# Token block: graph attention, top-k similarity mixing, gated FFN, routed experts

A Trainium2 kernel in raw Bass, and a series of changes to it. Each change is traced through the code, then its result is given.

The kernel keeps 1024 tokens as T = 8 tiles of 128 rows in `xr` and works on them in halves or in the three `PARTS`. PE, ACT and DVE each walk the one list `SCHEDULE` in their own instruction streams, and counted semaphores such as `xn_ready`, `xnT_copied`, `down_done` and `a2T_done` order the engines. The generator `below` finds each row's 76th largest similarity from a guessed threshold and the sixteen values under it; DVE emits it in pieces, `STEPS` in all, between other stages as `FILL` says, and its tail raises `found_ready`. PE sums kept similarity weights and their transposes into PSUM banks 6 and 7 in `kept`, and DVE adds them to `xr` in `attn`. A routed expert layer then gathers normalised rows and scatters scaled results into `out`.

## The inputs

The reference program's inputs, by name, type and shape:

~~~text
x: float32 [4, 256, 256]
ctx_512: float32 [4, 256, 64]
g_xattn: float32 [2]
g_ffn: float32 [2]
L0_xattn_W0: float32 [8, 64, 32]
L0_xattn_a_self0: float32 [8, 32]
L0_xattn_a_neigh0: float32 [8, 32]
L0_xattn_b0: float32 [8, 32]
L0_xattn_W1: float32 [8, 256, 32]
L0_xattn_a_self1: float32 [8, 32]
L0_xattn_a_neigh1: float32 [8, 32]
L0_xattn_b1: float32 [8, 32]
L0_ffn_gate_w: float32 [704, 256]
L0_ffn_up_w: float32 [704, 256]
L0_ffn_down_w: float32 [256, 704]
L0_ffn_gate_s: float32 [704]
L0_ffn_up_s: float32 [704]
L0_ffn_down_s: float32 [256]
L1_xattn_Wq: float32 [64, 64]
L1_xattn_Wk: float32 [64, 64]
L1_xattn_gamma_raw: float32 []
L1_ffn_gate_w: float32 [8, 256]
L1_ffn_w1: float32 [8, 512, 256]
L1_ffn_w2: float32 [8, 256, 512]
L1_ffn_w3: float32 [8, 512, 256]
~~~

## The kernel

This version passes the check below. Parts that the changes do not touch are left out, as marked.

~~~python
from contextlib import ExitStack
import concourse.bass as bass
from concourse import mybir
F32, I32, U32, BF16 = mybir.dt.float32, mybir.dt.int32, mybir.dt.uint32, mybir.dt.bfloat16
ALU = mybir.AluOpType
ACT = mybir.ActivationFunctionType
AX = mybir.AxisListType
P = 128
B, N, C = 4, 256, 256
T = B * N // P
D = 64
H, FO = 8, 32
WX = H * FO + 2 * H
INTER = 704
IT = -(-INTER // P)
E, F = 8, 512
TOPK = max(1, int(N * 0.3))
ROUNDS = -(-TOPK // 8)
GUESS, AIM, SLOPES = 0.524, TOPK - 9, (100.0, 140.0)
HUGE = 2.0 ** 100
SLOTS = 2 * B * N
NB = SLOTS // P + E - 1
NL = NB + 2
PAIRS_MIN, PAIRS_MAX = SLOTS // P // 2, (NB - 1) // 2
PAD = 4096
HT = T // 2
HN = HT * P
EPS = 1e-5
BIG = 1e10
LEAD, ULPS, LOGIT = 2e4, 2.0 ** -21, 2000.0
def rows(ap):
    n = 1
    for s in ap.shape:
        n *= s
    flat = ap if len(ap.shape) == 1 else ap.rearrange("a b -> (a b)")
    return flat.rearrange("(a n) -> a n", a=1).to_broadcast([P, n])
def build(nc, x_in, ctx_in, ctxT_in, g_xattn, g_ffn, gamma, w0_in, w0T_in, b0_in, w1_in, w1T_in, a_in, b1_in,
          gw_in, uw_in, dw_in, gs_in, us_in, ds_in, wq_in, wk_in, rg_in, e1_in, e3_in, e2_in,
          out, force_general=False):
    xn3_dram = nc.dram_tensor("xn3_rows", [B * N, C], F32, kind="Internal").ap()
    ctx = ExitStack()
    with ctx:
        def sb(name, shape, dt=F32):
            return ctx.enter_context(nc.sbuf_tensor(name, shape, dt))
        def sem(name):
            return ctx.enter_context(nc.semaphore(name))
        PS = ctx.enter_context(nc.psum_tensor("PS", [P, 8, 512], F32))
        ident = sb("ident", [P, P])
        ones = sb("ones", [P, P])
        before = sb("before", [P, P])
        iota_p = sb("iota_p", [P, P])
        iota_e = sb("iota_e", [P, E])
        iota_q = sb("iota_q", [P, E])
        iota_b = sb("iota_b", [P, NL])
        token = sb("token", [P, 2, 2 * T])
        nhalf = sb("nhalf", [P, HT])
        x = sb("x", [P, T, C])
        ctx_s = sb("ctx_s", [P, T, D])
        ctxT = sb("ctxT", [D, B * N])
        w0x = sb("w0x", [D, WX])
        w1x = sb("w1x", [P, 2, WX])
        b0 = sb("b0", [P, 2])
# ... lines 63 to 102 left out
        work = sb("work", [P, 2, N])
        a2 = sb("a2", [P, T, N])
        row_stat = sb("row_stat", [P, T, 6])
        row_mv = sb("row_mv", [P, T, 2])
        row_dev = sb("row_dev", [P, T])
        half_power = sb("half_power", [P, T])
        guess = sb("guess", [P, T])
        bar = sb("bar", [P, 4, T])
        signs = sb("signs", [P, T])
# ... lines 112 to 141 left out
        O = sb("O", [P, 2, T, E])
# ... lines 143 to 167 left out
        RH = sb("RH", [P, 6, 2 * T, NL], BF16)
# ... lines 169 to 247 left out
        rows_stored = sem("rows_stored")
        out_stored = sem("out_stored")
        scores_done = sem("scores_done")
        scores_read = sem("scores_read")
# ... lines 252 to 261 left out
        list_ready = sem("list_ready")
        coef_ready = sem("coef_ready")
        gidx_set = sem("gidx_set")
        gathered = [sem(f"gathered{q}") for q in range(2)]
        xgT_done = sem("xgT_done")
        xgT_copied = sem("xgT_copied")
        up1_done = sem("up1_done")
        up3_done = sem("up3_done")
        silu_tanh = sem("silu_tanh")
        w_ready = sem("w_ready")
        gated = sem("gated")
        hhT_done = sem("hhT_done")
        hhT_copied = sem("hhT_copied")
        y_done = sem("y_done")
        y_scaled = sem("y_scaled")
        sidx_set = sem("sidx_set")
        scattered = [sem(f"scattered{q}") for q in range(2)]
        CONSTS = 15
        BANK = (6, 4)
        WARM_UP = 12
        PARTS = ((0, HT), (HT, HT // 2), (HT + HT // 2, HT // 2))
        TURN_BANK = (6, 0, 2)
        SCHEDULE = ([("queries", 0), ("pick", 0), ("graph_hot", 0), ("pick", 1), ("graph_first", 0),
                     ("graph_hidden", 0), ("hidden_elu", 0), ("sims", 0), ("graph_hot", 1), ("spread", 0),
                     ("logits", 0),
                     ("scales", 0), ("graph_first", 1), ("count", 0), ("graph_feat", 0), ("move", 1),
                     ("graph_hidden", 1), ("hidden_elu", 1), ("count", 1), ("graph_out", 0),
                     ("graph_feat", 1), ("graph_elu", 0), ("move", 2), ("graph_out", 1),
                     ("sigmoids", 0),
                     ("graph_check", 0), ("norm_ffn", 0), ("turn_ffn", 0), ("graph_elu", 1)]
                    + [("ffn_up", 0, 0), ("graph_check", 1), ("norm_ffn", 1), ("ffn_up", 0, 1), ("ffn_up", 0, 2),
                       ("turn_ffn", 1), ("ffn_up", 0, 3), ("ffn_up", 0, 4), ("ffn_up", 0, 5), ("lost", 0),
                       ("keep", 0), ("keep", 1)]
                    + [("ffn_down", 0), ("attn_stats", 0), ("ffn_up", 1, 0), ("kept", 0), ("attn", 0),
                       ("moe_stats", 0), ("ffn_up", 1, 1), ("norm_moe", 0), ("ffn_up", 1, 2), ("turn_moe", 0),
                       ("ffn_up", 1, 3), ("router", 0), ("ffn_up", 1, 4), ("choices", 0), ("ffn_up", 1, 5)]
                    + [("ffn_down", 1), ("attn_stats", 1), ("kept", 1), ("ffn_down", 2), ("attn_stats", 2), ("attn", 1),
                       ("moe_stats", 1), ("attn", 2), ("moe_stats", 2), ("norm_moe", 1), ("turn_moe", 1),
                       ("norm_moe", 2), ("turn_moe", 2), ("router", 1), ("router", 2), ("choices", 1),
                       ("choices", 2)])
        order = lambda names: {stage: n for n, stage in enumerate(s for s in SCHEDULE if s[0] in names)}
        LN = order(("pick", "norm_ffn", "attn_stats", "moe_stats"))
        XT = order(("turn_ffn", "turn_moe"))
        HEAD_STEPS = 12
        PRE_STEPS, MID_STEPS, POST_STEPS = 3, 7, 5
        BATCH_STEPS = PRE_STEPS + MID_STEPS + POST_STEPS + 2 * H * HEAD_STEPS
        def pairs_in_use(engine):
            engine.wait_ge(blocks_ready, 1)
            return engine.value_load(blocks[0:1, 1:2], min_val=PAIRS_MIN, max_val=PAIRS_MAX)
        block = ctx.enter_context(nc.Block())
        @block.sync
        def _(sp):
            xv = x_in.rearrange("(t p) c -> p t c", p=P)
            sp.dma_start(x[:, 0:HT, :], xv[:, 0:HT, :]).then_inc(x_loaded[0], 16)
            sp.dma_start(ctxT[:, :], ctxT_in).then_inc(qk_loaded, 16)
            sp.dma_start(ctx_s[:, :, :], ctx_in.rearrange("(t p) d -> p t d", p=P)).then_inc(ctx_loaded, 16)
            sp.dma_start(w0x[:, 0:H * FO], w0_in).then_inc(gat_loaded, 16)
            sp.dma_start(w1x[:, :, 0:H * FO], w1_in.rearrange("(k p) n -> p k n", p=P)).then_inc(gat_loaded, 16)
            sp.dma_start(b0[:, :], b0_in).then_inc(gat_loaded, 16)
            sp.dma_start(b1[:, :], rows(b1_in)).then_inc(gat_loaded, 16)
            sp.dma_start(x[:, HT:T, :], xv[:, HT:T, :]).then_inc(x_loaded[1], 16)
            full = INTER // P
            for w, src in ((gw, gw_in), (uw, uw_in)):
                sp.dma_start(w[:, :, :], src.rearrange("(k p) n -> p k n", p=P)).then_inc(ffn_loaded, 16)
            for v, src in ((gs, gs_in), (us, us_in)):
                sp.dma_start(v[:, :], src).then_inc(ffn_loaded, 16)
            sp.dma_start(dw[:, 0:full, :], dw_in[0:full * P, :].rearrange("(k p) n -> p k n", p=P))\
              .then_inc(ffn_loaded, 16)
            sp.dma_start(dw[0:INTER - full * P, full, :], dw_in[full * P:INTER, :]).then_inc(ffn_loaded, 16)
            sp.dma_start(dsr[:, :], rows(ds_in)).then_inc(ffn_loaded, 16)
            sp.dma_start(rg[:, :, :], rg_in.rearrange("(k p) n -> p k n", p=P)).then_inc(router_loaded, 16)
            def load_expert(e):
                for w, src in ((e1, e1_in), (e3, e3_in), (e2, e2_in)):
                    sp.dma_start(w[:, e * 1024:(e + 1) * 1024], src[e]).then_inc(experts_loaded, 16)
            for e in range(2):
                load_expert(e)
            sp.wait_ge(graph_over, 2)
            for e in (2, 3, 4, 7):
                load_expert(e)
            for p, (t, n) in enumerate(PARTS):
                if p == 1:
                    sp.wait_ge(down_done, len(PARTS))
                    load_expert(5)
                    load_expert(6)
                sp.wait_ge(x3_ready, p + 1)
                sp.dma_start(out.rearrange("(t p) c -> p t c", p=P)[:, t:t + n, :],
                             xr[:, t:t + n, :]).then_inc(out_stored, 16)
                sp.wait_ge(xn_ready, XT["turn_moe", p] + 1)
                sp.dma_start(xn3_dram.rearrange("(t p) c -> p t c", p=P)[:, t:t + n, :],
                             xn[:, t % HT:t % HT + n, :]).then_inc(rows_stored, 16)
            sp.wait_ge(out_stored, 16 * len(PARTS))
            sp.wait_ge(rows_stored, 16 * len(PARTS))
        @block.gpsimd
        def _(pool):
            done = [0]
            def own(ins):
                done[0] += 1
                ins.then_inc(pool_done, 1)
                pool.wait_ge(pool_done, done[0])
            pool.memset(ones[:, :], 1.0).then_inc(consts, 1)
            pool.memset(nhalf[:, :], -0.5).then_inc(consts, 1)
            pool.memset(one8[:, :], 1.0).then_inc(consts, 1)
            own(pool.memset(ident[:, :], 0.0))
            pool.affine_select(out=ident[:, :], in_=ident[:, :], compare_op=ALU.not_equal, fill=1.0,
                               base=0, pattern=[[-1, P]], channel_multiplier=1).then_inc(consts, 1)
            own(pool.memset(before[:, :], 1.0))
            pool.affine_select(out=before[:, :], in_=before[:, :], compare_op=ALU.is_gt, fill=0.0,
                               base=0, pattern=[[1, P]], channel_multiplier=-1).then_inc(consts, 1)
# ... lines 370 to 381 left out
            pool.wait_ge(consts, CONSTS)
            for (name, i), n in LN.items():
                if (name, i) == ("norm_ffn", 0):
                    pool.wait_ge(row_var_ready, 1)
                    pool.tensor_tensor(row_dev[:, :], row_mv[:, :, 1], half_power[:, :], ALU.pow)\
                        .then_inc(row_dev_ready, 1)
                first, tiles = (PARTS[i][0] % HT, PARTS[i][1]) if name in ("attn_stats", "moe_stats") else (0, HT)
                pool.wait_ge(var_ready, n + 1)
                pool.tensor_tensor(rstd[:, first:first + tiles], veps[:, first:first + tiles],
                                   nhalf[:, 0:tiles], ALU.pow).then_inc(rstd_ready, 1)
            def gather(j, q):
                pool.tensor_copy(gidx[q][:, :], idsu[:, bass.ds(j, 1)]).then_inc(gidx_set, 1)
                pool.wait_ge(gidx_set, j + 1)
                pool.sem_inc(pool_passed)
                pool.indirect_dma_start(
                    out=xg[q], out_offset=None, in_=xn3_dram,
                    in_offset=bass.IndirectOffsetOnAxis(ap=gidx[q][:, 0:1], axis=0),
                    bounds_check=bound, oob_is_err=False).then_inc(gathered[q], 16)
            def scatter(j, q):
# ... lines 401 to 404 left out
                pool.indirect_dma_start(
                    out=out, out_offset=bass.IndirectOffsetOnAxis(ap=sidx[q][:, 0:1], axis=0),
                    in_=yv[q], in_offset=None,
                    bounds_check=bound, oob_is_err=False, compute_op=ALU.add).then_inc(scattered[q], 16)
            bound = pool.to_reg(B * N - 1)
            pool.wait_ge(list_ready, 1)
            pool.wait_ge(rows_stored, 16 * len(PARTS))
            pool.wait_ge(out_stored, 16 * len(PARTS))
            gather(0, 0)
            gather(1, 1)
# ... lines 415 to 439 left out
        def _(act):
# ... lines 441 to 452 left out
            def queries(h):
                for q in range(2):
                    act.wait_ge(qk_done, q + 1)
                    act.activation(th[0:D, q, :], PS[0:D, q, :], copy).then_inc(qk_copied, 1)
                for q in range(2):
                    act.wait_ge(qk_done, q + 3)
                    act.activation(hT[0:D, q, :], PS[0:D, 2 + q, :], copy).then_inc(qk_copied, 1)
            def sims(h):
                for q in range(4):
                    act.wait_ge(sim_done, q + 1)
                    act.activation(sim[:, 2 * q:2 * q + 2, :], PS[:, q, :].rearrange("p (a n) -> p a n", a=2),
                                   copy, scale=1.0 / 16.0).then_inc(sim_copied, 1)
# ... lines 465 to 472 left out
            def count(n):
                act.wait_ge(guess_ready, n + 1)
                for t in range(T):
                    ins = act.activation(a2[:, t, :], sim[:, t, :], ACT.Sign, bias=bar[:, n, t:t + 1],
                                         accum_out=signs[:, t:t + 1])
                ins.then_inc(row_counted, 1)
            def sigmoids(h):
                act.wait_ge(row_counted, 2)
                act.activation(a2[:, :, :], sim[:, :, :], ACT.Tanh, scale=0.5).then_inc(act_done, 1)
                act.wait_ge(act_done, 1)
                act.activation(a2[:, :, :], a2[:, :, :], copy, bias=1.0).then_inc(sig_ready, 1)
            def graph_hot(h):
                for b in range(2):
                    act.wait_ge(hotT_done, 2 * h + b + 1)
                    act.activation(hotT[h][:, b, :, :], PS[:, BANK[h] + b, :].rearrange("p (m n) -> p m n", m=2),
                                   copy).then_inc(hotT_copied, 1)
            def graph_first(h):
                act.wait_ge(g0_done, h + 1)
                act.activation(g0T[h][:, :], PS[0:D, BANK[h], :], copy).then_inc(g0_copied, 1)
            def graph_hidden(h):
                act.wait_ge(gat_loaded, 16 * 4)
                act.wait_ge(h0_done, h + 1)
                for k in range(2):
                    ins = act.activation(z[h][:, k * HN:(k + 1) * HN], PS[:, BANK[h] + k, :], ACT.Exp, bias=b0[:, k:k + 1])
                ins.then_inc(h0_exp, 1)
            def graph_feat(h):
                for i in range(HT):
                    act.wait_ge(feat_done, HT * h + i + 1)
                    act.activation(feat[h][:, i, :], PS[:, BANK[h] + i % 2, 0:WX], copy).then_inc(feat_copied, 1)
            def graph_out(h):
                act.wait_ge(out1_done, h + 1)
                act.activation(z[h][:, :], PS[:, BANK[h]:BANK[h] + 2, :].rearrange("p b n -> p (b n)"), ACT.Exp).then_inc(out1_exp, 1)
            def general_path(h):
# ... lines 506 to 517 left out
                act.wait_ge(sem_g, 1 + 2 * BATCH_STEPS)
            def graph_check(h):
                act.wait_ge(flag_ready, h + 1)
                r = act.value_load(flag[0:1, h:h + 1], min_val=0, max_val=1)
                with act.If(r):
                    general_path(h)
            def turn_ffn(h):
                act.wait_ge(xnT_done, XT["turn_ffn", h] + 1)
                act.activation(xnT[:, h, :, :], PS[:, 6:8, :], copy).then_inc(xnT_copied, 1)
            def turn_moe(p):
                t, n = PARTS[p]
                bank, at = TURN_BANK[p], (t % HT) * P
                act.wait_ge(xnT_done, XT["turn_moe", p] + 1)
                act.wait_ge(ffn_u_done, IT * (t // HT + 1))
                act.activation(xnT[:, t // HT, :, at:at + n * P], PS[:, bank:bank + 2, 0:n * P], copy)\
                   .then_inc(xnT_copied, 1)
            def ffn_up(h, it):
                n = h * IT + it
                M = min(P, INTER - it * P)
# ... lines 537 to 553 left out
            def copy_xgT(j, q):
                act.wait_ge(xgT_done, j + 1)
                act.activation(xgT[q], PS[:, 4, q * 256:(q + 1) * 256].rearrange("p (k n) -> p k n", k=2),
                               copy).then_inc(xgT_copied, 1)
            def silu(j, q):
                act.wait_ge(up1_done, j + 1)
                act.activation(th[:, q, :], PS[:, q, :], ACT.Tanh, scale=0.5).then_inc(silu_tanh, 1)
            def copy_hhT(j, q):
                act.wait_ge(hhT_done, j + 1)
                act.activation(hhT[q], PS[:, 5, :], copy).then_inc(hhT_copied, 1)
            def scale_y(j, q):
                act.wait_ge(y_done, j + 1)
                act.wait_ge(coef_ready, 1)
                act.activation(yv[q], PS[:, 6 + q, 0:C], copy,
                               scale=coef[:, bass.ds(j, 1)]).then_inc(y_scaled, 1)
# ... lines 569 to 592 left out
        def _(dve):
            done = [0]
            def own(ins):
                done[0] += 1
                ins.then_inc(dve_done, 1)
                dve.wait_ge(dve_done, done[0])
            def mark(ins):
                done[0] += 1
                ins.then_inc(dve_done, 1)
                return done[0]
            def after(n):
                dve.wait_ge(dve_done, n)
            def stats(src, tiles=HT, at=0):
                for i in range(tiles):
                    ins = dve.bn_stats(stat[:, at + i, :], src[:, i, :])
                own(ins)
                for i in range(tiles):
                    ins = dve.bn_aggr(mv[:, at + i, :], stat[:, at + i, :])
                own(ins)
                dve.tensor_scalar(veps[:, at:at + tiles], mv[:, at:at + tiles, 1], EPS, None, ALU.add)\
                   .then_inc(var_ready, 1)
            def deviations(n):
                search(FILL.get(("deviation", n), 0))
                dve.wait_ge(rstd_ready, n + 1)
            FILL = {("norm_ffn", 0): 2, ("graph_elu", 1): 1, ("norm_ffn", 1): 1, ("ffn_up", 0, 0): 1,
                    ("ffn_up", 0, 1): 1, ("ffn_up", 0, 2): 1, ("ffn_up", 0, 3): 1, ("ffn_up", 0, 4): 9}
            def half(t, h):
                return t[:, h * HT:(h + 1) * HT, :]
            def spread(h):
                dve.wait_ge(sim_copied, 4)
                for t in range(T):
                    ins = dve.bn_stats(row_stat[:, t, :], sim[:, t, :])
                own(ins)
                for t in range(T):
                    ins = dve.bn_aggr(row_mv[:, t, :], row_stat[:, t, :])
                ins.then_inc(row_var_ready, 1)
                dve.wait_ge(row_dev_ready, 1)
                own(dve.scalar_tensor_tensor(out=guess[:, :], in0=row_dev[:, :], scalar=-GUESS, in1=row_mv[:, :, 0],
                                             op0=ALU.mult, op1=ALU.subtract))
                dve.tensor_copy(bar[:, 0, :], guess[:, :]).then_inc(guess_ready, 1)
            def move(n):
                dve.wait_ge(row_counted, n)
                own(dve.tensor_scalar(step[:, :], signs[:, :], 0.5 / SLOPES[n - 1],
                                      (N / 2 - AIM) / SLOPES[n - 1], ALU.mult, ALU.add))
                own(dve.tensor_tensor(step[:, :], step[:, :], row_dev[:, :], ALU.mult))
                own(dve.tensor_tensor(guess[:, :], guess[:, :], step[:, :], ALU.subtract))
                dve.tensor_copy(bar[:, n, :], guess[:, :]).then_inc(guess_ready, 1)
            def below():
                own(dve.tensor_scalar(guess[:, :], guess[:, :], -1.0, None, ALU.mult))
                for t in range(0, T, 2):
                    pair = ((0, t), (1, t + 1))
                    for q, i in pair:
                        ins = dve.tensor_scalar(work[:, q, :], sim[:, i, :], guess[:, i:i + 1], 0.0, ALU.is_ge, ALU.add,
                                                accum_out=above[:, i:i + 1])
                        n = mark(ins)
                    after(n)
                    for q, i in pair:
                        n = mark(dve.scalar_tensor_tensor(out=work[:, q, :], in0=work[:, q, :], scalar=-HUGE,
                                                          in1=sim[:, i, :], op0=ALU.mult, op1=ALU.add))
                    yield
                    after(n)
                    for q, i in pair:
                        n = mark(dve.max(out=top16[:, i, 0:8], in_=work[:, q, :]))
                    after(n)
                    for q, i in pair:
                        n = mark(dve.match_replace(out=work[:, q, :], in_to_replace=top16[:, i, 0:8],
                                                   in_values=work[:, q, :], imm_value=-HUGE))
                    yield
                    after(n)
                    for q, i in pair:
                        n = mark(dve.max(out=top16[:, i, 8:16], in_=work[:, q, :]))
                    after(n)
                own(dve.tensor_scalar(above[:, :], above[:, :], -1.0, float(TOPK - 1), ALU.mult, ALU.add))
                own(dve.tensor_tensor(which[:, :, :], iota_16[:, :].unsqueeze(1).to_broadcast([P, T, 16]),
                                      above[:, :].unsqueeze(2).to_broadcast([P, T, 16]), ALU.is_equal))
                own(dve.tensor_reduce(found[:, 0, :], which[:, :, :], AX.X, ALU.add))
                own(dve.tensor_tensor(which[:, :, :], which[:, :, :], top16[:, :, :], ALU.mult))
                own(dve.tensor_reduce(bar[:, 3, :], which[:, :, :], AX.X, ALU.add))
                own(dve.tensor_reduce(found[:, 1, 0:1], found[:, 0, :], AX.X, ALU.min))
                dve.tensor_scalar(found[:, 1, 1:2], found[:, 1, 0:1], -1.0, 1.0 if not force_general else 2.0,
                                  ALU.mult, ALU.add).then_inc(found_ready, 1)
                yield
            searching = below()
            STEPS = 2 * (T // 2) + 1
            steps_done = [0]
            def search(n):
                while n and steps_done[0] < STEPS:
                    next(searching)
                    steps_done[0] += 1
                    n -= 1
            def search_in_full():
                one = 2 * ROUNDS
                for t in range(T):
                    for r in range(ROUNDS):
# ... lines 687 to 691 left out
                        if r < ROUNDS - 1:
                            dve.match_replace(out=work[:, 0, :], in_to_replace=top8[:, :], in_values=src,
                                              imm_value=-HUGE).then_inc(full_search, 1)
                    k = (TOPK - 1) % 8
                    dve.tensor_copy(bar[:, 3, t:t + 1], top8[:, k:k + 1]).then_inc(full_search, 1)
                dve.wait_ge(full_search, T * one)
            def keep(h):
# ... lines 699 to 706 left out
                for t in range(h * HT, (h + 1) * HT):
                    dve.scalar_tensor_tensor(out=a2[:, t, :], in0=sim[:, t, :], scalar=bar[:, 3, t:t + 1],
                                             in1=a2[:, t, :], op0=ALU.is_ge, op1=ALU.mult).then_inc(a2_ready, 1)
            def pick(h):
                if h == 0:
                    dve.wait_ge(consts, CONSTS)
                dve.wait_ge(x_loaded[h], 16)
                stats(half(x, h))
                deviations(LN["pick", h])
                for i in range(HT):
                    ins = dve.tensor_scalar(mask[h][:, i, :], x[:, h * HT + i, :], mv[:, i, 0:1],
# ... lines 718 to 742 left out
            def hidden_elu(h):
                dve.wait_ge(h0_exp, h + 1)
                own(dve.tensor_scalar(z[h][:, :], z[h][:, :], 1.0, 1.0, ALU.min, ALU.subtract))
                for k in range(2):
                    ins = dve.scalar_tensor_tensor(out=h0T[h][:, k, :], in0=PS[:, BANK[h] + k, :],
                                                   scalar=b0[:, k:k + 1], in1=z[h][:, k * HN:(k + 1) * HN], op0=ALU.add, op1=ALU.max)
                ins.then_inc(h0_ready, 1)
            def graph_feat(h):
# ... lines 751 to 761 left out
                dve.tensor_scalar(gmin[:, h, 1:2], gmin[:, h, 0:1], -1.0, 1.0 if not force_general else 2.0,
                                  ALU.mult, ALU.add).then_inc(good_ready, 1)
            def graph_elu(h):
                dve.wait_ge(out1_exp, h + 1)
                own(dve.tensor_scalar(z[h][:, :], z[h][:, :], 1.0, 1.0, ALU.min, ALU.subtract))
                own(dve.tensor_tensor(z[h][:, :], PS[:, BANK[h]:BANK[h] + 2, :].rearrange("p b n -> p (b n)"),
                                      z[h][:, :], ALU.max))
            def add_graph(h):
                xh = half(xr, h).rearrange("p t c -> p (t c)")
                dve.scalar_tensor_tensor(out=xh, in0=z[h][:, :], scalar=tg[:, 0:1], in1=xh,
                                         op0=ALU.mult, op1=ALU.add).then_inc(graph_over, 1)
                dve.wait_ge(graph_over, h + 1)
            def general_path(h):
                g = general[h]
                dve.memset(gnm[:, :], 0.0).then_inc(g, 1)
                def step(at, ins):
                    ins.then_inc(g, 1)
                def heads(start, at, b):
# ... lines 780 to 845 left out
                dve.wait_ge(g, 1 + 2 * BATCH_STEPS)
            def graph_check(h):
                dve.wait_ge(bad_counted, h + 1)
                dve.tensor_scalar(flag[:, h:h + 1], PS[:, 3, 0:1], 1.0, None, ALU.min).then_inc(flag_ready, 1)
# ... lines 850 to 854 left out
            def normalise(t, tiles):
                for i in range(t % HT, t % HT + tiles):
                    ins = dve.tensor_scalar(xn[:, i, :], xr[:, t - t % HT + i, :], mv[:, i, 0:1], rstd[:, i:i + 1],
                                            ALU.subtract, ALU.mult)
                return ins
            def norm_ffn(h):
                if h == 1:
                    dve.wait_ge(xnT_done, 1)
                stats(half(xr, h))
                deviations(LN["norm_ffn", h])
                normalise(h * HT, HT).then_inc(xn_ready, 1)
            def ffn_up(h, it):
                n = h * IT + it
                M = min(P, INTER - it * P)
                dve.wait_ge(ffn_tanh, n + 1)
                own(dve.scalar_tensor_tensor(out=wbuf[0:M, n % 2, :], in0=th[0:M, n % 2, :], scalar=1.0,
                                             in1=PS[0:M, n % 2, :], op0=ALU.add, op1=ALU.mult))
                dve.wait_ge(ffn_u_done, n + 1)
                if h == 1:
                    dve.wait_ge(down_done, 1)
                dve.scalar_tensor_tensor(out=hT[0:M, it, :], in0=wbuf[0:M, n % 2, :], scalar=cgu[0:M, it:it + 1],
                                         in1=PS[0:M, 2 + n % 2, :], op0=ALU.mult, op1=ALU.mult)\
                   .then_inc(ffn_h_ready, 1)
            def ffn_down(p):
                t, n = PARTS[p]
                bank = 4 + (t % HT) // 2
                y = z[t // HT][:, 0:n * C]
                xp = xr[:, t:t + n, :].rearrange("p t c -> p (t c)")
                dve.wait_ge(down_done, p + 1)
                dve.tensor_tensor(y.rearrange("p (t c) -> p t c", t=n),
                                  PS[:, bank:bank + n // 2, :].rearrange("p b (t c) -> p (b t) c", t=2),
                                  dsr[:, :].unsqueeze(1).to_broadcast([P, n, C]), ALU.mult).then_inc(down_read, 1)
                dve.wait_ge(down_read, p + 1)
                own(dve.tensor_tensor(xp, xp, y, ALU.add))
            def attn_stats(p):
                t, n = PARTS[p]
                stats(xr[:, t:t + n, :], n, t % HT)
            def attn(p):
                t, n = PARTS[p]
                deviations(LN["attn_stats", p])
                cols = slice(t % HT, t % HT + n)
                own(dve.tensor_scalar(rs[:, 0, 0:n], rstd[:, cols], cc[:, 2:3], None, ALU.mult))
                dve.scalar_tensor_tensor(out=rs[:, 1, 0:n], in0=mv[:, cols, 0], scalar=-1.0, in1=rs[:, 0, 0:n],
                                         op0=ALU.mult, op1=ALU.mult)
                own(dve.tensor_scalar(rs[:, 2, 0:n], rs[:, 0, 0:n], 1.0, None, ALU.add))
                for i in range(n):
                    ins = dve.tensor_scalar(xr[:, t + i, :], xr[:, t + i, :], rs[:, 2, i:i + 1],
                                            rs[:, 1, i:i + 1], ALU.mult, ALU.add)
                own(ins)
                dve.wait_ge(a2T_done, t // HT + 1)
                xp = xr[:, t:t + n, :].rearrange("p t c -> p (t c)")
                bank = 6 + (t % HT) // 2
                dve.scalar_tensor_tensor(out=xp, in0=PS[:, bank:bank + n // 2, :].rearrange("p b c -> p (b c)"),
                                         scalar=cc[:, 3:4], in1=xp, op0=ALU.mult, op1=ALU.add)\
                   .then_inc(x3_ready, 1)
                dve.wait_ge(x3_ready, p + 1)
            def moe_stats(p):
                t, n = PARTS[p]
                stats(xr[:, t:t + n, :], n, t % HT)
            def norm_moe(p):
                t, n = PARTS[p]
                if p == 0:
                    dve.wait_ge(xnT_done, XT["turn_ffn", 1] + 1)
                else:
                    dve.wait_ge(rows_stored, 16)
                    dve.wait_ge(xnT_done, XT["turn_moe", 0] + 1)
                deviations(LN["moe_stats", p])
                normalise(t, n).then_inc(xn_ready, 1)
            def choices(p):
                t0, n = PARTS[p]
                dve.wait_ge(scores_done, p + 1)
                dve.tensor_copy(sc[:, t0:t0 + n, :], PS[:, TURN_BANK[p], 0:n * E].rearrange("p (t e) -> p t e", t=n))\
# ... lines 927 to 933 left out
                own(ins)
            steps = dict(pick=pick, spread=spread, move=move, keep=keep, scales=scales, hidden_elu=hidden_elu, graph_feat=graph_feat,
                         graph_elu=graph_elu, graph_check=graph_check, norm_ffn=norm_ffn, ffn_up=ffn_up,
                         ffn_down=ffn_down, attn_stats=attn_stats, attn=attn, moe_stats=moe_stats, norm_moe=norm_moe,
                         choices=choices)
            for stage in SCHEDULE:
                name, *at = stage
                if name in steps:
                    steps[name](*at)
                search(FILL.get(stage, 0))
            own(dve.tensor_copy(idxf[:, :, :], ix8[:, :, 0:2]))
            by_choice = lambda ap: ap.rearrange("p t k -> p k t").unsqueeze(3).to_broadcast([P, 2, T, E])
            flat4 = lambda a: a[:, :, :, :].rearrange("p k t e -> p (k t e)")
            both = lambda a: a.unsqueeze(1).to_broadcast([P, 2, T, E])
# ... lines 948 to 1031 left out
            for n in range(1, 3):
                ins = dve.tensor_tensor(coef[:, :], coef[:, :], PS[:, 7, n * NL:(n + 1) * NL], ALU.add)
                if n == 1:
                    own(ins)
            ins.then_inc(coef_ready, 1)
            def gate(j, me):
                dve.wait_ge(silu_tanh, j + 1)
                dve.scalar_tensor_tensor(out=wbuf[:, me, :], in0=th[:, me, :], scalar=1.0, in1=PS[:, me, :],
                                         op0=ALU.add, op1=ALU.mult).then_inc(w_ready, 1)
                dve.wait_ge(w_ready, j + 1)
                dve.wait_ge(up3_done, j + 1)
                dve.tensor_tensor(hh[me], wbuf[:, me, :], PS[:, 2 + me, :], ALU.mult).then_inc(gated, 1)
            gate(0, 0)
            def pair(i, first=False):
                for q in range(2):
                    j = i * 2 + (1 + q)
                    if q or not first:
                        dve.wait_ge(hhT_done, j - 1)
                    gate(j, (q + 1) % 2)
# ... lines 1051 to 1054 left out
        def _(pe):
            def queries(h):
                pe.wait_ge(qk_loaded, 48)
                for n, w in ((0, wq), (1, wk)):
                    for q in range(2):
                        pe.matmul(PS[0:D, 2 * n + q, :], w[:, :], ctxT[:, q * 512:(q + 1) * 512],
                                  start=True, stop=True).then_inc(qk_done, 1)
# ... lines 1062 to 1101 left out
            def graph_hidden(h):
                pe.wait_ge(g0_copied, h + 1)
                pe.wait_ge(gat_loaded, 16 * 4)
                for k in range(2):
                    mm = pe.matmul(PS[:, BANK[h] + k, :], w0x[:, k * P:(k + 1) * P], g0T[h][:, :], start=True, stop=True)
                mm.then_inc(h0_done, 1)
# ... lines 1108 to 1127 left out
            def general_path(h):
# ... lines 1129 to 1170 left out
                pe.wait_ge(g, 1 + 2 * BATCH_STEPS)
            def graph_check(h):
                pe.wait_ge(good_ready, h + 1)
                pe.wait_ge(sim_copied, 4)
# ... lines 1175 to 1179 left out
                with pe.If(r):
                    general_path(h)
            def turn_tokens(n, bank, at, tiles):
                pe.wait_ge(xn_ready, n + 1)
                for i in range(tiles):
                    for k in range(2):
                        mm = pe.transpose(PS[:, bank + k, i * P:(i + 1) * P], xn[:, at + i, k * P:(k + 1) * P],
                                          ident[:, :])
                mm.then_inc(xnT_done, 1)
            def turn_ffn(h):
                turn_tokens(XT["turn_ffn", h], 6, 0, HT)
                if h == 0:
                    pe.wait_ge(ffn_loaded, 16 * 7)
            def ffn_up(h, it):
                n = h * IT + it
                M = min(P, INTER - it * P)
                if n >= 2:
                    pe.wait_ge(ffn_h_ready, n - 1)
                if it == 0:
                    pe.wait_ge(xnT_copied, XT["turn_ffn", h] + 1)
                for w, bank, ready in ((gw, n % 2, ffn_g_done), (uw, 2 + n % 2, ffn_u_done)):
                    for k in range(2):
# ... lines 1202 to 1204 left out
            def ffn_down(p):
                t, n = PARTS[p]
                pe.wait_ge(ffn_h_ready, IT * (t // HT + 1))
                if p == 1:
                    pe.wait_ge(down_read, 1)
                for i in range(t % HT, t % HT + n):
                    for it in range(IT):
                        K = min(P, INTER - it * P)
                        mm = pe.matmul(PS[:, 4 + i // 2, (i % 2) * 256:(i % 2 + 1) * 256],
                                       hT[0:K, it, i * P:(i + 1) * P], dw[0:K, it, :],
                                       start=(it == 0), stop=(it == IT - 1))
                mm.then_inc(down_done, 1)
            def lost(h):
                pe.wait_ge(xnT_copied, XT["turn_ffn", 1] + 1)
                pe.wait_ge(found_ready, 1)
                pe.matmul(PS[:, 6, 0:1], ones[:, :], found[:, 1, 1:2], start=True, stop=True).then_inc(lost_counted, 1)
            def kept(h):
                pe.wait_ge(xnT_copied, XT["turn_ffn", 1] + 1)
                if h == 1:
                    pe.wait_ge(scores_read, 1)
                pe.wait_ge(a2_ready, HT * (h + 1))
                for b in range(2):
                    pe.matmul(PS[:, 6 + b, :], ident[:, :],
                              a2[:, h * HT + 2 * b:h * HT + 2 * b + 2, :].rearrange("p t n -> p (t n)"),
                              start=True, stop=False, skip_group_check=True)
                    for m in range(2):
                        for n in range(2):
                            mm = pe.matmul(PS[:, 6 + b, m * 256 + n * P:m * 256 + (n + 1) * P],
                                           a2[:, h * HT + 2 * b + n, m * P:(m + 1) * P], ident[:, :],
                                           start=False, stop=(m == 1 and n == 1), skip_group_check=True)
                mm.then_inc(a2T_done, 1)
            def turn_moe(p):
                t, n = PARTS[p]
                turn_tokens(XT["turn_moe", p], TURN_BANK[p], t % HT, n)
            def router(p):
                t, n = PARTS[p]
                pe.wait_ge(xnT_copied, XT["turn_moe", p] + 1)
# ... lines 1242 to 1248 left out
            def open_clock_gate(n):
                for _ in range(n):
                    pe.matmul(PS[:, 7, 0:P], ones[:, :], ident[:, :], start=True, stop=True)
# ... lines 1252 to 1260 left out
            pe.wait_ge(onehots_ready, 1)
            pe.wait_ge(down_read, len(PARTS))
            Os_flat = Os[:, :, :].rearrange("p e t -> p (e t)")
            pe.matmul(PS[:, 4, 0:E * T], ones[:, :], Os_flat, start=True, stop=True).then_inc(count_done, 1)
# ... lines 1265 to 1275 left out
            def turn_x(j, q):
                for k in range(2):
                    mm = pe.transpose(PS[:, 4, q * 256 + k * P:q * 256 + (k + 1) * P], xg[q][:, k * P:(k + 1) * P],
                                      ident[:, :])
                mm.then_inc(xgT_done, 1)
            def up(w, bank, q, at, ready):
                for k in range(2):
                    mm = pe.matmul(PS[:, bank + q, :], xgT[q][:, k, :], w[:, bass.ds(at + k * F, F)],
                                   start=(k == 0), stop=(k == 1))
                mm.then_inc(ready, 1)
            def turn_h(j, q):
                pe.wait_ge(gated, j + 1)
                for k in range(4):
                    mm = pe.transpose(PS[:, 5, k * P:(k + 1) * P], hh[q][:, k * P:(k + 1) * P], ident[:, :])
                mm.then_inc(hhT_done, 1)
            def down(j, q, at):
                pe.wait_ge(hhT_copied, j + 1)
                for k in range(4):
                    mm = pe.matmul(PS[:, 6 + q, 0:C], hhT[q][:, k * P:(k + 1) * P],
                                   e2[:, bass.ds(at + k * C, C)], start=(k == 0), stop=(k == 3))
                mm.then_inc(y_done, 1)
            def expert(j):
                return pe.value_load(eoff[0:1, bass.ds(j, 1)], min_val=0, max_val=(E - 1) * 1024)
# ... lines 1299 to 1311 left out
            def pair(i, first=False):
                for q in range(2):
# ... lines 1314 to 1329 left out
                    elif q:
                        pe.wait_ge(coef_ready, 1)
                    down(j - 1, other, last)
            pair(0, first=True)
# ... lines 1334 to 1340 left out
_OUT = "out_0_dram"
def kernel(**inputs):
# ... lines 1343 to 1347 left out
    def columns(v):
        return np.concatenate([v, np.zeros(pad, v.dtype)]).reshape(IT, P).T
    def by_head(layer):
        a = np.zeros((H, FO, 2, H), i["L0_xattn_a_self0"].dtype)
        for n, name in enumerate(("self", "neigh")):
            for h in range(H):
                a[h, :, n, h] = i[f"L0_xattn_a_{name}{layer}"][h]
        return a.reshape(H * FO, 2 * H)
    def expert(w, k):
        e, n, kp = w.shape
        return w.reshape(e, n, k, P).transpose(0, 3, 2, 1).reshape(e, P, k * n)
# ... lines 1359 to 1377 left out
    args = [nc.dram_tensor(k, v.shape, mybir.dt.from_np(v.dtype), kind="ExternalInput").ap()
            for k, v in arrays.items()]
    args.append(nc.dram_tensor(_OUT, [B * N, C], F32, kind="ExternalOutput").ap())
# ... lines 1381 to 1384 left out
~~~

## The check

Each version is built for the chip and then run in the instruction-level simulator with its race detector on. The run must end, and the outputs must be finite and agree with the reference within bounds. A version can fail by a data race (a PSUM bank conflict among them), a semaphore race, a deadlock, NaN or inf, wrong values, a read of memory that it has not written, or a refusal by the build. The simulator fills memory that was never written with NaN and refuses most reads of bytes that still belong to an earlier tile.

## Change 1, to the kernel above

~~~diff
--- before.py
+++ after.py
@@ -16,7 +16,7 @@
 E, F = 8, 512
 TOPK = max(1, int(N * 0.3))
 ROUNDS = -(-TOPK // 8)
-GUESS, AIM, SLOPES = 0.524, TOPK - 9, (100.0, 140.0)
+GUESS, AIM, SLOPE = 0.524, TOPK - 8, 100.0
 HUGE = 2.0 ** 100
 SLOTS = 2 * B * N
 NB = SLOTS // P + E - 1
@@ -287,10 +287,9 @@
                      ("scales", 0), ("graph_first", 1), ("count", 0), ("graph_feat", 0), ("move", 1),
                      ("graph_hidden", 1), ("hidden_elu", 1), ("count", 1), ("graph_out", 0),
                      ("graph_feat", 1), ("graph_elu", 0), ("move", 2), ("graph_out", 1),
-                     ("sigmoids", 0),
-                     ("graph_check", 0), ("norm_ffn", 0), ("turn_ffn", 0), ("graph_elu", 1)]
+                     ("graph_check", 0), ("norm_ffn", 0), ("turn_ffn", 0), ("graph_elu", 1), ("sigmoids", 0)]
                     + [("ffn_up", 0, 0), ("graph_check", 1), ("norm_ffn", 1), ("ffn_up", 0, 1), ("ffn_up", 0, 2),
-                       ("turn_ffn", 1), ("ffn_up", 0, 3), ("ffn_up", 0, 4), ("ffn_up", 0, 5), ("lost", 0),
+                       ("turn_ffn", 1), ("ffn_up", 0, 3), ("lost", 0), ("ffn_up", 0, 4), ("ffn_up", 0, 5),
                        ("keep", 0), ("keep", 1)]
                     + [("ffn_down", 0), ("attn_stats", 0), ("ffn_up", 1, 0), ("kept", 0), ("attn", 0),
                        ("moe_stats", 0), ("ffn_up", 1, 1), ("norm_moe", 0), ("ffn_up", 1, 2), ("turn_moe", 0),
@@ -615,7 +614,7 @@
                 search(FILL.get(("deviation", n), 0))
                 dve.wait_ge(rstd_ready, n + 1)
             FILL = {("norm_ffn", 0): 2, ("graph_elu", 1): 1, ("norm_ffn", 1): 1, ("ffn_up", 0, 0): 1,
-                    ("ffn_up", 0, 1): 1, ("ffn_up", 0, 2): 1, ("ffn_up", 0, 3): 1, ("ffn_up", 0, 4): 9}
+                    ("ffn_up", 0, 1): 1, ("ffn_up", 0, 2): 1, ("ffn_up", 0, 3): 9}
             def half(t, h):
                 return t[:, h * HT:(h + 1) * HT, :]
             def spread(h):
@@ -632,8 +631,7 @@
                 dve.tensor_copy(bar[:, 0, :], guess[:, :]).then_inc(guess_ready, 1)
             def move(n):
                 dve.wait_ge(row_counted, n)
-                own(dve.tensor_scalar(step[:, :], signs[:, :], 0.5 / SLOPES[n - 1],
-                                      (N / 2 - AIM) / SLOPES[n - 1], ALU.mult, ALU.add))
+                own(dve.tensor_scalar(step[:, :], signs[:, :], 0.5 / SLOPE, (N / 2 - AIM) / SLOPE, ALU.mult, ALU.add))
                 own(dve.tensor_tensor(step[:, :], step[:, :], row_dev[:, :], ALU.mult))
                 own(dve.tensor_tensor(guess[:, :], guess[:, :], step[:, :], ALU.subtract))
                 dve.tensor_copy(bar[:, n, :], guess[:, :]).then_inc(guess_ready, 1)
~~~

The change uses one `SLOPE` and a new `AIM` in `move`, and places `sigmoids` and `lost` elsewhere in `SCHEDULE`, with `FILL` to match. Two things are to be checked: whether DVE raises `found_ready` without needing anything PE issues after `lost`, and whether the moved `guess` leaves each row's threshold within `top16` or sends the row to the full search.

`FILL` grants 2 + 1 + 1 + 1 + 1 + 1 = 7 steps through `("ffn_up", 0, 2)`; the 9 asked for after `("ffn_up", 0, 3)` are cut to two by `STEPS` = 9, and the ninth emits the tail with `found_ready`. On DVE that stands behind `ffn_up(0, 3)`, which waits for `ffn_tanh` and `ffn_u_done` at 4, the fourth FFN tile, and this tile precedes `lost` in `SCHEDULE`. `below` itself waits only on `dve_done`. ACT's moved `sigmoids` needs `row_counted` at 2, from its own earlier counts. PE parked in `lost` is therefore always released.

The sum in `signs` is twice the count above the bar minus 256, so `step` becomes (count - 68) / 100, scaled by `row_dev`. After the moves, `below` measures `above` afresh against the final `guess` and compares 75 - `above` with `iota_16`. Counts 60 to 75 pick an entry of `top16`; any other leaves `found[:, 0, :]` at 0, and `found[:, 1, 1:2]` becomes 1 for `lost` to sum. This test uses neither `SLOPE` nor `AIM`, and the diff leaves its consumer alone.

Verdict: it passes the check.

Result: the version passed the check.

## Change 2, on top of change 1

~~~diff
--- before.py
+++ after.py
@@ -876,7 +876,7 @@
             def ffn_down(p):
                 t, n = PARTS[p]
                 bank = 4 + (t % HT) // 2
-                y = z[t // HT][:, 0:n * C]
+                y = z[0][:, 0:n * C]
                 xp = xr[:, t:t + n, :].rearrange("p t c -> p (t c)")
                 dve.wait_ge(down_done, p + 1)
                 dve.tensor_tensor(y.rearrange("p (t c) -> p t c", t=n),
@@ -887,6 +887,10 @@
             def attn_stats(p):
                 t, n = PARTS[p]
                 stats(xr[:, t:t + n, :], n, t % HT)
+            def kept(h):
+                dve.wait_ge(a2T_done, h + 1)
+                own(dve.tensor_tensor(z[1][:, :], half(a2, h).rearrange("p t c -> p (t c)"),
+                                      PS[:, 6:8, :].rearrange("p b c -> p (b c)"), ALU.add))
             def attn(p):
                 t, n = PARTS[p]
                 deviations(LN["attn_stats", p])
~~~

The change makes `ffn_down` put its product in `z[0]` for every part, and defines a DVE function `kept` that adds `a2` and banks 6 and 7 into `z[1]`. Two things are to be checked: whether every earlier use of `z[0]` has finished when each `ffn_down` writes it, and whether `attn` still reads the intended sums from `PS` given `steps` and `kept`.

`graph_elu(0)` takes ACT's exponentials behind `dve.wait_ge(out1_exp, h + 1)` and ends its last write of `z[0]` in `own`. `add_graph` reads `z[h]` and then waits on `graph_over`, so its read is over when it returns. `ffn_down(0)` writes columns 0 to 1023 of `z[0]`, waits for `down_read` at 1, and adds them to `xr` inside `own`, which waits for that read to finish. `ffn_down(1)` and `ffn_down(2)` each write columns 0 to 511 after that and drain the same way, at `down_read` 2 and 3. One buffer thus serves three parts in turn.

The dict `steps` has no entry `kept`, and the loop calls a stage only under `if name in steps`. The new DVE function is never called, and `("kept", h)` stays a PE stage. `attn` still waits for `a2T_done` at `t // HT + 1` and reads banks 6 and 7, or bank 6, or bank 7. After `kept(1)`, `ffn_down(2)` uses bank 5 and `turn_moe` banks 0 to 3, so the sums stand until they are read.

Verdict: it passes the check.

Result: the version passed the check.

## Change 3, to the kernel above

~~~diff
--- before.py
+++ after.py
@@ -288,14 +288,15 @@
                      ("graph_hidden", 1), ("hidden_elu", 1), ("count", 1), ("graph_out", 0),
                      ("graph_feat", 1), ("graph_elu", 0), ("move", 2), ("graph_out", 1),
                      ("sigmoids", 0),
-                     ("graph_check", 0), ("norm_ffn", 0), ("turn_ffn", 0), ("graph_elu", 1)]
-                    + [("ffn_up", 0, 0), ("graph_check", 1), ("norm_ffn", 1), ("ffn_up", 0, 1), ("ffn_up", 0, 2),
-                       ("turn_ffn", 1), ("ffn_up", 0, 3), ("ffn_up", 0, 4), ("ffn_up", 0, 5), ("lost", 0),
+                     ("graph_check", 0), ("norm_ffn", 0), ("turn_ffn", 0), ("graph_elu", 1), ("graph_check", 1)]
+                    + [("ffn_up", 0, 0), ("ffn_up", 0, 1), ("norm_ffn", 1), ("ffn_up", 0, 2),
+                       ("ffn_up", 0, 3), ("ffn_up", 0, 4), ("turn_ffn", 1), ("ffn_up", 0, 5), ("lost", 0),
                        ("keep", 0), ("keep", 1)]
-                    + [("ffn_down", 0), ("attn_stats", 0), ("ffn_up", 1, 0), ("kept", 0), ("attn", 0),
+                    + [("ffn_down", 0), ("kept", 0), ("attn_stats", 0), ("ffn_up", 1, 0), ("attn", 0),
                        ("moe_stats", 0), ("ffn_up", 1, 1), ("norm_moe", 0), ("ffn_up", 1, 2), ("turn_moe", 0),
-                       ("ffn_up", 1, 3), ("router", 0), ("ffn_up", 1, 4), ("choices", 0), ("ffn_up", 1, 5)]
-                    + [("ffn_down", 1), ("attn_stats", 1), ("kept", 1), ("ffn_down", 2), ("attn_stats", 2), ("attn", 1),
+                       ("ffn_up", 1, 3), ("router", 0), ("ffn_up", 1, 4), ("choices", 0), ("ffn_up", 1, 5),
+                       ("kept", 1)]
+                    + [("ffn_down", 1), ("attn_stats", 1), ("ffn_down", 2), ("attn_stats", 2), ("attn", 1),
                        ("moe_stats", 1), ("attn", 2), ("moe_stats", 2), ("norm_moe", 1), ("turn_moe", 1),
                        ("norm_moe", 2), ("turn_moe", 2), ("router", 1), ("router", 2), ("choices", 1),
                        ("choices", 2)])
@@ -614,8 +615,9 @@
             def deviations(n):
                 search(FILL.get(("deviation", n), 0))
                 dve.wait_ge(rstd_ready, n + 1)
-            FILL = {("norm_ffn", 0): 2, ("graph_elu", 1): 1, ("norm_ffn", 1): 1, ("ffn_up", 0, 0): 1,
-                    ("ffn_up", 0, 1): 1, ("ffn_up", 0, 2): 1, ("ffn_up", 0, 3): 1, ("ffn_up", 0, 4): 9}
+            FILL = {("move", 2): 1, ("deviation", LN["norm_ffn", 0]): 1, ("graph_check", 1): 6,
+                    ("deviation", LN["norm_ffn", 1]): 2, ("ffn_up", 0, 0): 4, ("ffn_up", 0, 1): 2,
+                    ("ffn_up", 0, 2): 1, ("ffn_up", 0, 3): 2, ("ffn_up", 0, 4): 3, ("ffn_up", 0, 5): 2}
             def half(t, h):
                 return t[:, h * HT:(h + 1) * HT, :]
             def spread(h):
~~~

The change reorders `SCHEDULE`, moving `graph_check`, `norm_ffn`, `turn_ffn` and `kept` stages, and spreads the `search` steps over other stages through `FILL`. Two things are to be checked: whether every read of banks 6 and 7 by `attn(0)`, `turn_moe(0)` and `choices(0)` precedes the writes of `kept(1)`, and whether the search step after `move(2)` changes `guess` only once `bar` has its copy.

`attn(0)` reads banks 6 and 7 and waits on its own `x3_ready`; only later does `norm_moe(0)` raise `xn_ready` to 3, for which PE's `turn_moe(0)` waits. ACT copies that transpose out and raises `xnT_copied` to 3, for which PE's `router(0)` waits. `choices(0)` copies scores from bank 6, and `kept(1)` still waits at `pe.wait_ge(scores_read, 1)` before its matmuls. All these stages precede `kept(1)`, and DVE's `choices(0)` needs nothing PE issues after it, so the writes follow the reads without a circle. Until `attn(2)`, `ffn_down` uses only banks 4 and 5.

`move(2)` ends with the copy of `guess` into `bar[:, 2, :]`, and `("move", 2): 1` makes the negation of `guess` follow on the same engine. The Trainium skill, on PSUM, gives VectorE a strict FIFO queue, so the copy starts its reads first, and the stale data that it measures on VectorE come from a read after a write; this is a write after a read, for which it gives no measurement and which the queue alone does not prove safe, so the copy only likely has its values. `count` reads `bar`, never `guess`.

The steps add up to 1 + 1 + 6 and the ninth after `ffn_up(0, 0)`, where 4 are asked for, before `lost`.

Verdict: it passes the check.

Result: the version passed the check.

## Change 4, on top of change 3

~~~diff
--- before.py
+++ after.py
@@ -16,7 +16,7 @@
 E, F = 8, 512
 TOPK = max(1, int(N * 0.3))
 ROUNDS = -(-TOPK // 8)
-GUESS, AIM, SLOPES = 0.524, TOPK - 9, (100.0, 140.0)
+GUESS, AIM, SLOPE = 0.524, TOPK - 8, 100.0
 HUGE = 2.0 ** 100
 SLOTS = 2 * B * N
 NB = SLOTS // P + E - 1
@@ -278,7 +278,7 @@
         scattered = [sem(f"scattered{q}") for q in range(2)]
         CONSTS = 15
         BANK = (6, 4)
-        WARM_UP = 12
+        WARM_UP, WARM_UP_FFN = 12, 10
         PARTS = ((0, HT), (HT, HT // 2), (HT + HT // 2, HT // 2))
         TURN_BANK = (6, 0, 2)
         SCHEDULE = ([("queries", 0), ("pick", 0), ("graph_hot", 0), ("pick", 1), ("graph_first", 0),
@@ -615,9 +615,8 @@
             def deviations(n):
                 search(FILL.get(("deviation", n), 0))
                 dve.wait_ge(rstd_ready, n + 1)
-            FILL = {("move", 2): 1, ("deviation", LN["norm_ffn", 0]): 1, ("graph_check", 1): 6,
-                    ("deviation", LN["norm_ffn", 1]): 2, ("ffn_up", 0, 0): 4, ("ffn_up", 0, 1): 2,
-                    ("ffn_up", 0, 2): 1, ("ffn_up", 0, 3): 2, ("ffn_up", 0, 4): 3, ("ffn_up", 0, 5): 2}
+            FILL = {("norm_ffn", 0): 2, ("graph_elu", 1): 1, ("norm_ffn", 1): 1, ("ffn_up", 0, 0): 1,
+                    ("ffn_up", 0, 1): 1, ("ffn_up", 0, 2): 1, ("ffn_up", 0, 3): 9}
             def half(t, h):
                 return t[:, h * HT:(h + 1) * HT, :]
             def spread(h):
@@ -634,8 +633,7 @@
                 dve.tensor_copy(bar[:, 0, :], guess[:, :]).then_inc(guess_ready, 1)
             def move(n):
                 dve.wait_ge(row_counted, n)
-                own(dve.tensor_scalar(step[:, :], signs[:, :], 0.5 / SLOPES[n - 1],
-                                      (N / 2 - AIM) / SLOPES[n - 1], ALU.mult, ALU.add))
+                own(dve.tensor_scalar(step[:, :], signs[:, :], 0.5 / SLOPE, (N / 2 - AIM) / SLOPE, ALU.mult, ALU.add))
                 own(dve.tensor_tensor(step[:, :], step[:, :], row_dev[:, :], ALU.mult))
                 own(dve.tensor_tensor(guess[:, :], guess[:, :], step[:, :], ALU.subtract))
                 dve.tensor_copy(bar[:, n, :], guess[:, :]).then_inc(guess_ready, 1)
~~~

The change replaces `SLOPES` with one `SLOPE`, raises `AIM` by one, adds a constant `WARM_UP_FFN`, and gives `FILL` fewer entries under the same `SCHEDULE`. Two things are to be checked: whether the stages named in `FILL` carry `search` through to `found_ready` before DVE waits on the result of `lost`, and whether rows whose threshold falls outside `top16` are still detected.

`SCHEDULE` keeps `("graph_check", 1)` ahead of the FFN tiles. Along it, `FILL` grants 2 steps after `norm_ffn(0)`, one after `graph_elu(1)`, one each after `ffn_up(0, 0)`, `ffn_up(0, 1)`, `norm_ffn(1)` and `ffn_up(0, 2)`, which makes 7, and the 9 after `ffn_up(0, 3)` are cut to two by `STEPS` = 9. The ninth emits the tail with `found_ready`. On DVE two FFN tiles still lie between it and `keep(0)`. On PE `lost` comes after `ffn_up(0, 5)`, while the search waits only on `dve_done`, behind a tile whose matmuls PE has already issued. The count reaches 1 with no help from `lost`.

`AIM` = 68 and `SLOPE` enter only `move`, which shifts `guess`. `below` then counts `above` against that `guess` and forms 75 - `above`. Counts 60 to 75 match one entry of `iota_16`; any other row leaves 0 in `found[:, 0, :]`, the minimum becomes 0, and `found[:, 1, 1:2]` becomes 1 for the sum in `lost`. Detection rests on the measured count. No printed line reads `WARM_UP_FFN`.

Verdict: it passes the check.

Result: the version passed the check.

## Change 5, to the kernel above

~~~diff
--- before.py
+++ after.py
@@ -889,6 +889,10 @@
             def attn_stats(p):
                 t, n = PARTS[p]
                 stats(xr[:, t:t + n, :], n, t % HT)
+            def kept(h):
+                dve.wait_ge(a2T_done, h + 1)
+                own(dve.tensor_tensor(z[1][:, :], half(a2, h).rearrange("p t c -> p (t c)"),
+                                      PS[:, 6:8, :].rearrange("p b c -> p (b c)"), ALU.add))
             def attn(p):
                 t, n = PARTS[p]
                 deviations(LN["attn_stats", p])
@@ -901,10 +905,8 @@
                     ins = dve.tensor_scalar(xr[:, t + i, :], xr[:, t + i, :], rs[:, 2, i:i + 1],
                                             rs[:, 1, i:i + 1], ALU.mult, ALU.add)
                 own(ins)
-                dve.wait_ge(a2T_done, t // HT + 1)
                 xp = xr[:, t:t + n, :].rearrange("p t c -> p (t c)")
-                bank = 6 + (t % HT) // 2
-                dve.scalar_tensor_tensor(out=xp, in0=PS[:, bank:bank + n // 2, :].rearrange("p b c -> p (b c)"),
+                dve.scalar_tensor_tensor(out=xp, in0=z[1][:, (t % HT) * C:(t % HT + n) * C],
                                          scalar=cc[:, 3:4], in1=xp, op0=ALU.mult, op1=ALU.add)\
                    .then_inc(x3_ready, 1)
                 dve.wait_ge(x3_ready, p + 1)
~~~

The change defines a DVE function `kept` that adds `a2` and banks 6 and 7 into `z[1]`, and makes `attn` read `z[1]` in place of `PS`, without its wait on `a2T_done`. Two things are to be checked: whether `z[1]` holds the intended sums for its half when `attn` reads it, and whether no `ffn_down` write to `z[1]` comes between.

The loop over `SCHEDULE` calls a DVE stage only under `if name in steps`, and the dict `steps` lists `keep` but not `kept`. The new function is therefore never called; `("kept", 0)` runs on PE alone, filling banks 6 and 7 that no `attn` now reads. When `attn(0)` takes columns 0 to 1023 of `z[1]`, the last stage printed as writing them is `graph_elu(1)`: the graph branch's result for the other half. `ffn_down(0)` wrote `z[0]`. So `xr` of part 0 gains graph features times `cc[:, 3:4]` where similarity sums belong, and the first tokens come out wrong.

In the second half, `ffn_down(1)` and `ffn_down(2)` both use `z[t // HT]` with t = 4 and 6, that is `z[1]`, columns 0 to 511. Both stand before `("attn", 1)`, so `attn(1)` adds part 2's FFN product to part 1, and `attn(2)` reads old graph values from columns 512 to 1023. `ffn_down(2)` also follows `("kept", 1)`, so it would overwrite sums placed there. That second fault is met later, since part 0 is already wrong.

Verdict: it gives wrong values.

Result: the version gave wrong values.

~~~text
output 0 (4, 256, 256): relative error 8.150e-01 (under 2e-2 is asked for); farthest at (0, 137, 221): 0.20594742894172668 for -0.1283341944217682
~~~
